# A change to a kernel

A Trainium2 kernel in raw Bass. Each change is traced through the code before it is run; then its result is given, and at the end why.

## The inputs

From the reference program:

~~~python
kernel_name = 'mk_xattn_ffn_d4_seqx_r8_530e8c'
~~~

The reference program's inputs, by name, type and shape:

~~~text
x: float32 [4, 256, 256]
itok_BxS_13_99985: int32 [4, 256]
ctx_2048: float32 [4, 256, 256]
L0_ffn_w1: float32 [682, 256]
L0_ffn_w3: float32 [682, 256]
L0_ffn_w2: float32 [256, 682]
L1_xattn_w: float32 [256]
L1_xattn_u: float32 [256]
L1_ffn_gate_weight: float32 [64, 256]
L1_ffn_inv_mapping: int32 [8, 8]
L1_ffn_mask_up_W: float32 [8, 256, 8]
L1_ffn_gate_W: float32 [8, 176, 256]
L1_ffn_gate_qa: float32 [8, 8, 8, 256]
L1_ffn_gate_qb: float32 [8, 8, 176, 8]
L1_ffn_gate_scale: float32 [8, 176]
L1_ffn_up_W: float32 [8, 176, 256]
L1_ffn_up_qa: float32 [8, 8, 8, 256]
L1_ffn_up_qb: float32 [8, 8, 176, 8]
L1_ffn_up_scale: float32 [8, 176]
L1_ffn_down_W: float32 [8, 256, 176]
L1_ffn_down_qa: float32 [8, 8, 8, 176]
L1_ffn_down_qb: float32 [8, 8, 256, 8]
L1_ffn_down_scale: float32 [8, 256]
L1_ffn_sh_gate_W: float32 [352, 256]
L1_ffn_sh_up_W: float32 [352, 256]
L1_ffn_sh_down_W: float32 [256, 352]
L2_xattn_Wq: float32 [256, 256]
L2_xattn_bq: float32 [256]
L2_xattn_Wkv: float32 [256, 512]
L2_xattn_bkv: float32 [512]
L2_xattn_Wp: float32 [256, 256]
L2_xattn_bp: float32 [256]
L2_ffn_w1: float32 [704, 256]
L2_ffn_w2: float32 [704, 256]
L2_ffn_w3: float32 [256, 704]
L3_xattn_Wq: float32 [256, 256]
L3_xattn_Wg: float32 [256, 256]
L3_xattn_bg: float32 [256]
L3_xattn_Wkv: float32 [512, 256]
L3_xattn_Wo: float32 [256, 256]
L3_ffn_gate_w: float32 [1024, 256]
L3_ffn_up_w: float32 [1024, 256]
L3_ffn_down_w: float32 [256, 1024]
~~~

## The kernel

This version passes the check below. Parts that the changes do not touch are left out, as marked.

~~~python
from contextlib import ExitStack
import math
import concourse.bass as bass
from concourse import mybir
ALU = mybir.AluOpType
ACT = mybir.ActivationFunctionType
AX = mybir.AxisListType
F32 = mybir.dt.float32
BF16 = mybir.dt.bfloat16
I32 = mybir.dt.int32
F32R = mybir.dt.float32r
P = 128
D = 256
KC = D // P
BATCH = 4
SEQ = 256
TOK = BATCH * SEQ
TT = TOK // P
HALF = 512
TH = TOK // HALF
TOKENS_PER_EXPERT = 12500 // 4
NF = 8
NK = 8
NR = 8
NE = NF * NK
TOP = 6
INNER = 176
REST = INNER - P
PACK = 64 + REST
GATES = NE + NF
SLOT_LOADED = 16 * 21
HEADS = 16
# ... lines 33 to 42 left out
def build(nc, a, out, stop=None):
# ... lines 44 to 47 left out
    with ExitStack() as ctx:
        def sb(name, shape, dt=F32):
            return ctx.enter_context(nc.sbuf_tensor(name, shape, dt))
        def sem(name):
            return ctx.enter_context(nc.semaphore(name))
        ps = ctx.enter_context(nc.psum_tensor("ps", [P, 8, 512], F32))
        x_t = sb("x_t", [P, KC, TOK])
        xn_t = sb("xn_t", [P, KC, TOK])
# ... lines 56 to 63 left out
        ident = sb("ident", [P, P])
# ... lines 65 to 128 left out
        gw_t = c([KC, NE])
# ... lines 130 to 137 left out
        esel = c([NE])
        gate_parts = c([2, TOK], F32R)
# ... lines 140 to 147 left out
        slots = []
        for _ in range(2):
            slots.append(dict(
                main=c([2, D]), rest=c([D]), qa=c([D]),
                d=c([KC, PACK + P]), dqa=c([PACK + P]), qb=c([P]), qb_rest=c([P]),
                s_main=c([2]), s_rest=c([1]), s_down=c([KC]),
# ... lines 154 to 167 left out
        rt = dict(mx=c([TT]), sum=c([TT]), e=c([TT, NE]), sc=c([TT, NE + 2]), top=c([TT, 8]),
                  mr=c([TT, NE + 2]), wd=c([TT, NE]), wdT=c([TOK]), fl=c([TT, NE]), fm=c([TT, NE]),
                  gmx=c([TT * NF]), gt=c([TT, GATES]))
        moe = dict(xe=xc[:, 0], s=xc[:, 1], h=sq[:, 0, :], pack=sq[:, 1, :], wr=act_buf[:, :, :], sr=hid_buf[:, :, :],
# ... lines 172 to 221 left out
        wt_l3 = [c([KC, H3]), c([KC, H3]), c([8, D])]
# ... lines 223 to 226 left out
        xn_tok = c([TT, D])
        xq_t = c([KC, TOK])
# ... lines 229 to 231 left out
        x_tok = c([TT, D])
        res = c([2, D])
        dve_step, act_step, pool_step = sem("dve_step"), sem("act_step"), sem("pool_step")
        const_ready = sem("const_ready")
        load = {n: sem("load_" + n) for n in ("ctx", "x", "tid", "l0", "l1", "mu", "wku", "inv", "moe0", "moe1",
                                               "l2x", "l2", "l3x", "bg", "l3")}
        turned, evac_act, evac_dve = sem("turned"), sem("evac_act"), sem("evac_dve")
        weights_fixed = sem("weights_fixed")
        x_ready = sem("x_ready")
        ln_mean, ln_xc, ln_sq, ln_var, ln_sd, ln_diag, ln_rows, xn_ready = (sem(n) for n in (
            "ln_mean", "ln_xc", "ln_sq", "ln_var", "ln_sd", "ln_diag", "ln_rows", "xn_ready"))
        hid_ready, act_ready, gated, hid_used, y_ready = (sem(n) for n in (
            "hid_ready", "act_ready", "gated", "hid_used", "y_ready"))
        xn_high, xn_low, hid_high, hid_low = (sem(n) for n in ("xn_high", "xn_low", "hid_high", "hid_low"))
        tern_part, tern_sum = sem("tern_part"), sem("tern_sum")
        mx_step = sem("mx_step")
        exp_in, exp_out = sem("exp_in"), sem("exp_out")
        rt_logits, rt_wd, rt_wdt, rt_wdt_sb, rt_flat, rt_gt, rt_gatest, rt_gates_sb = (sem(n) for n in (
            "rt_logits", "rt_wd", "rt_wdt", "rt_wdt_sb", "rt_flat", "rt_gt", "rt_gatest", "rt_gates_sb"))
        moe_masked, moe_fixed, moe_turn_a, moe_turn_d, moe_ev_act, moe_ev_dve, slots_clear = (sem(n) for n in (
            "moe_masked", "moe_fixed", "moe_turn_a", "moe_turn_d", "moe_ev_act", "moe_ev_dve", "slots_clear"))
        moe_xh, moe_xl, moe_high = sem("moe_xh"), sem("moe_xl"), sem("moe_high")
        (moe_mu, moe_wrm, moe_srm, moe_xe, moe_wr, moe_sr, moe_a, moe_aw, moe_h, moe_s, moe_sm, moe_hg, moe_ad,
         moe_awd, moe_y, moe_x) = (sem(n) for n in (
             "moe_mu", "moe_wrm", "moe_srm", "moe_xe", "moe_wr", "moe_sr", "moe_a", "moe_aw", "moe_h", "moe_s",
             "moe_sm", "moe_hg", "moe_ad", "moe_awd", "moe_y", "moe_x"))
        pj_ready, pj_used, v_ready, qk_split, head_turned, head_copied = (sem(n) for n in (
            "pj_ready", "pj_used", "v_ready", "qk_split", "head_turned", "head_copied"))
        vn_ready, vn_turned, v_copied = sem("vn_ready"), sem("vn_turned"), sem("v_copied")
        att_s, att_max, att_bias, att_exp, att_round, att_t, att_copied, att_o, att_o_used = (sem(n) for n in (
            "att_s", "att_max", "att_bias", "att_exp", "att_round", "att_t", "att_copied", "att_o",
            "att_o_used"))
        att_rz = sem("att_rz")
        ot_turned, ot_copied, att_done = sem("ot_turned"), sem("ot_copied"), sem("att_done")
        lx_kv, lx_min_r, lx_exp_r, lx_kf, lx_v, lx_sum, lx_bd = (sem(n) for n in (
            "lx_kv", "lx_min_r", "lx_exp_r", "lx_kf", "lx_v", "lx_sum", "lx_bd"))
        lx_qg, lx_qmin_r, lx_act, lx_qf, lx_att, lx_or, lx_x = (sem(n) for n in (
            "lx_qg", "lx_qmin_r", "lx_act", "lx_qf", "lx_att", "lx_or", "lx_x"))
        xt_turned, xt_copied, xq_ready, xq_turned, xq_copied = (sem(n) for n in (
            "xt_turned", "xt_copied", "xq_ready", "xq_turned", "xq_copied"))
        m_gu, m_act, m_mul, m_h, m_ht, m_htc, m_o, m_res = (sem(n) for n in (
            "m_gu", "m_act", "m_mul", "m_h", "m_ht", "m_htc", "m_o", "m_res"))
        stored = [sem("stored_even"), sem("stored_odd")]
        groups = []
        def turn_in(rows, nat, dst, wait, fixed):
            full = rows // P
            todo = [(r, 2) for r in range(0, full - 1, 2)]
# ... lines 279 to 283 left out
            for r0, ws in todo:
# ... lines 285 to 287 left out
                groups.append((turns, [(dst[:, :, r0:r0 + n], P, 0, 256, n)], wait, fixed))
        def turn_out(cols, nat, dst, wait, fixed):
            full = cols // P
            for c0 in range(0, full, 2):
# ... lines 292 to 294 left out
                groups.append((turns, [(dst[:, c0:c0 + n, :], P, 0, 256, 256)], wait, fixed))
            if cols % P:
                w = cols % P
                turns = [(w, P, r * P, nat[:, r, full * P:cols]) for r in range(KC)]
                groups.append((turns, [(dst[0:w, full:full + 1, :], w, 0, 256, 256)], wait, fixed))
# ... lines 300 to 304 left out
        def tokens_turned(nat, dst, wait):
# ... lines 306 to 357 left out
        def copy_out(eng, name, dve, part=None):
            for g in part_of(name, part):
# ... lines 360 to 362 left out
                for dst, m, col, step, n in groups[g][1]:
                    k = dst.shape[1]
                    src = ps[0:m, 6 + g % 2, col:col + k * step].rearrange("p (k n) -> p k n", k=k)[:, :, 0:n]
# ... lines 366 to 380 left out
        l1 = std_ffn("l1", wt_l1, H1)
# ... lines 382 to 389 left out
        LN = dict(l0x=0, l0=1, wkv=2, l1=3, l2x=4, l2=5, l3x=6, l3=7)
# ... lines 391 to 406 left out
        def _(sp):
            sp.dma_start(x_nat, a["x"].rearrange("b (c p) d -> p (b c) d", p=P)).then_inc(load["x"], 16)
            sp.dma_start(ctx_nat, a["ctx_2048"].rearrange("b (c p) d -> p (b c) d", p=P)).then_inc(load["ctx"], 16)
            sp.dma_start(tid, a["itok_BxS_13_99985"].rearrange("b s -> (b s)").partition_broadcast(P)
                         ).then_inc(load["tid"], 16)
            def rows_in(dst, src, s):
                full = src.shape[0] // P
                sp.dma_start(dst[:, 0:full, :], src[0:full * P, :].rearrange("(c p) d -> p c d", p=P)).then_inc(s, 16)
                if src.shape[0] % P:
                    sp.dma_start(dst[0:src.shape[0] % P, full, :], src[full * P:, :]).then_inc(s, 16)
# ... lines 417 to 420 left out
            sp.dma_start(gw_nat[0:NE, :], a["L1_ffn_gate_weight"]).then_inc(load["mu"], 16)
            for k in range(KC):
                sp.dma_start(mu_nat[:, k], a["L1_ffn_mask_up_W"][:, k * P:(k + 1) * P, :].rearrange("f p k -> p f k")
                             ).then_inc(load["mu"], 16)
            sp.dma_start(inv_row[0:NE], a["L1_ffn_inv_mapping"].rearrange("f k -> (f k)").partition_broadcast(NE)
                         ).then_inc(load["inv"], 16)
# ... lines 427 to 430 left out
            def load_slot(f, s):
                b = slots[s]
                done = load[f"moe{s}"]
                f1 = bass.ds(f, 1)
                def go(dst, src, columns=False):
                    sp.dma_start(dst, src, allow_slow_non_contiguous=columns).then_inc(done, 16)
# ... lines 437 to 479 left out
            sp.dma_start(att_small["bpp"], a["L2_xattn_bp"].rearrange("(k p) -> p k", p=P),
                             allow_slow_non_contiguous=True).then_inc(load["l2x"], 16)
            sp.wait_ge(x_ready, 2 * LN["l2"] + 2)
            for w, n in zip(lx_nat, ("L3_xattn_Wq", "L3_xattn_Wg", "L3_xattn_Wo", "L3_xattn_Wkv")):
                rows_in(w, a[n], load["l3x"])
            sp.dma_start(bg, a["L3_xattn_bg"].rearrange("(k p) -> p k", p=P),
                             allow_slow_non_contiguous=True).then_inc(load["bg"], 16)
# ... lines 487 to 493 left out
        def _(pool):
# ... lines 495 to 533 left out
            pool.wait_ge(x_ready, 2 * LN["wkv"] + 2)
# ... lines 535 to 541 left out
        def _(pe):
            def mm(o, l, r, start, stop):
                return pe.matmul(o, l, r, start=start, stop=stop)
            def ln_mean_of(name, h):
                L = LN[name]
                n = 2 * L + h
                pe.wait_ge(x_ready, 2 * L + (2 if name == "l1" else h + 1))
                if n:
                    pe.wait_ge(ln_xc, n)
                for k in range(KC):
                    last = mm(ps[:, ln_bank(name, h), :], mean_w[:, :], x_t[:, k, tok(h)], k == 0, k == KC - 1)
                last.then_inc(ln_mean, 1)
            def ln_var_of(name, h):
                n = 2 * LN[name] + h
                pe.wait_ge(ln_sq, n + 1)
                if n:
                    pe.wait_ge(xn_ready, n)
                for j in range(4):
                    for k in range(KC):
                        last = mm(ps[:, ln_bank(name, h) + 1, j:j + 1], sq[:, k, j * P:(j + 1) * P], mean_w[:, 0:1],
                                  k == 0, k == KC - 1)
                last.then_inc(ln_var, 1)
            def ln_rows_of(name, h):
                pe.wait_ge(ln_diag, 2 * LN[name] + h + 1)
                mm(ps[:, ln_bank(name, h) + 1, :], ones[:, :], rsd_diag[:, :, :].rearrange("p a b -> p (a b)"), True,
                   True).then_inc(ln_rows, 1)
            def ffn(s, between=None):
# ... lines 569 to 572 left out
                for h in range(TH):
# ... lines 574 to 576 left out
                    else:
                        pe.wait_ge(xn_ready, 2 * L + h + 1)
# ... lines 579 to 621 left out
            def ternary(n):
                pe.wait_ge(tern_part, n)
                if n == 1:
                    pe.wait_ge(xn_ready, 2)
                mm(ps[:, 7, 0:6], ones[:, :], tern_s[n - 1][:, 0:6], True, True).then_inc(tern_sum, 1)
# ... lines 627 to 633 left out
            ln_mean_of("l0x", 0)
            pe_turn(pe, "ctx")
            ln_var_of("l0x", 0)
            ln_rows_of("l0x", 0)
# ... lines 638 to 642 left out
            ln_mean_of("wkv", 1)
            ln_var_of("wkv", 1)
            ln_rows_of("wkv", 1)
            pe.wait_ge(xn_ready, 2 * LN["wkv"] + 2)
# ... lines 647 to 676 stand in the diff
            def turn_first(f, s):
                b = slots[s]
                pe.wait_ge(moe_fixed, f + 1)
                for k in range(KC):
                    turned(P, 1, k * P, b["qa"][:, k * P:(k + 1) * P])
                turned(PACK, 1, 320, b["dqa"][0:64, 0:PACK])
                turned(P, 1, 256, b["dqa"][0:64, PACK:]).then_inc(moe_turn_a, 1)
                for j in range(2):
                    for k in range(KC):
                        last = turned(P, 3, (2 * j + k) * P, b["main"][:, j, k * P:(k + 1) * P])
                last.then_inc(moe_turn_d, 1)
            def turn_second(f, s):
                b = slots[s]
                for k in range(KC):
                    turned(P, 1, k * PACK, b["rest"][0:PACK, k * P:(k + 1) * P])
                turned(P, 1, 256, b["qb"])
                turned(P, 1, 384, b["qb_rest"][0:PACK]).then_inc(moe_turn_a, 1)
                for k in range(KC):
                    turned(P, 3, k * P, b["d"][:, k, PACK:])
# ... lines 696 to 701 stand in the diff
                if h == 0:
                    pe.wait_ge(moe_masked, f + 1)
                    pe.wait_ge(moe_ev_act, f * 2 + 1)
                if not (isinstance(f, int) and n == 0):
                    pe.wait_ge(moe_sr, n)
                mm(ps[:, 7, :], rep_r[0:GATES, :], g[0], True, False)
                mm(ps[:, 7, :], rep_r[0:GATES, :], g[1], False, True).then_inc(moe_wrm, 1)
                for o in range(KC):
                    high, low = (mu_parts[0:GATES, j, o * P:(o + 1) * P] for j in range(2))
                    mm(ps[:, o, :], high, g[0], True, False)
                    mm(ps[:, o, :], high, g[1], False, False)
                    last = mm(ps[:, o, :], low, g[0], False, True)
# ... lines 714 to 716 left out
                mm(ps[:, 7, :], sc_rep_r[0:GATES, :], g[1], False, True).then_inc(moe_srm, 1)
# ... lines 718 to 724 left out
            def codes(f, s, h):
                n = f * 2 + h
                if h == 0:
                    pe.wait_ge(moe_ev_act, f * 2 + 1)
                    pe.wait_ge(moe_ev_dve, f * 2 + 1)
                pe.wait_ge(moe_xl, n + 1)
                in_parts(ps[:, 0, :], slots[s]["qaT"], h, True, True).then_inc(moe_a, 1)
            def inner(f, s, h, last_expert):
                n = f * 2 + h
                b, aw = slots[s], moe["aw"]
                if h == 0:
                    pe.wait_ge(moe_ev_act, f * 2 + 2)
                if h == 0:
                    pe.wait_ge(moe_ev_dve, f * 2 + 2)
                elif not last_expert:
                    pe.wait_ge(moe_ev_dve, f * 2 + 3)
# ... lines 741 to 744 left out
                mm(ps[:, 2, :], b["qbT"][0:64, :], aw[0:64, :], False, True).then_inc(moe_h, 1)
                mm(ps[:, 3, :], b["qbT"][64:128, :], aw[64:128, :], False, True).then_inc(moe_h, 1)
                mm(ps[0:PACK, 4, :], b["qb_restT"], aw, False, True).then_inc(moe_h, 1)
# ... lines 748 to 758 left out
            def result_second(f, s, h):
                n = f * 2 + h
                pe.wait_ge(moe_awd, n + 1)
                for o in range(KC):
                    last = mm(ps[:, 5 + o, :], slots[s]["packT"][0:PACK, o * P:(o + 1) * P], moe["pack"][0:PACK, :],
                              False, True)
                last.then_inc(moe_y, 1)
            def unit(f, s, h, final):
# ... lines 767 to 771 left out
                if not final:
                    pe.wait_ge(moe_xe, f * 2 + (h + 2))
                    (turn_first, turn_second)[h](f + 1, 1 - s)
                result_first(f, s, h)
# ... lines 776 to 787 stand in the diff
                for s in range(2):
                    for h in range(TH):
                        unit(pair * 2 + s, s, h, False)
            for f in (NF - 2, NF - 1):
                for h in range(TH):
                    unit(f, f % 2, h, f == NF - 1)
            pe.wait_ge(moe_x, 2 * NF + 1)
            ffn(l1, sums(2, 0))
            ln_mean_of("l2x", 1)
            pe.wait_ge(load["l2x"], 16 * 7)
            for n in range(2 * TT):
                t = n % TT
                src, w, row = (xn_t, wq2, bq_row) if n >= TT else (ctx_t, wkv2, bk_row)
# ... lines 801 to 803 left out
                if n == TT + TT // 2:
                    pe.wait_ge(xn_ready, 2 * LN["l2x"] + 2)
# ... lines 806 to 810 left out
                mm(o, ones[0:1, :], row, False, True).then_inc(pj_ready, 1)
# ... lines 812 to 819 left out
            for n in range(2 * HEADS):
                src = (k3, q3)[n // HEADS]
# ... lines 822 to 896 left out
            pe.wait_ge(x_ready, 2 * LN["l2"] + 2)
# ... lines 898 to 928 left out
            pe.wait_ge(xn_ready, 2 * LN["l3x"] + 2)
# ... lines 930 to 943 left out
            for b in range(BATCH):
                pe.wait_ge(lx_qf, b + 1)
                for j, w in enumerate((bd, dd)):
                    for m in range(KC):
                        last = mm(ps[:, 2 + j, m * SEQ:(m + 1) * SEQ], w[:, b, m, :], lx_q[:, b % 2, m, :], True, True)
# ... lines 949 to 951 left out
                pe_turn(pe, "l3", (b, BATCH))
                pe.wait_ge(lx_or, b + 1)
                if b:
                    pe.wait_ge(lx_x, b)
                for o in range(KC):
                    for k in range(KC):
                        last = mm(ps[:, 4, o * SEQ:(o + 1) * SEQ], lx_t[2][:, k, o * P:(o + 1) * P],
# ... lines 959 to 985 stand in the diff
                for k in range(KC):
                    for j in range(4):
                        t = 4 * h + j
# ... lines 989 to 1004 stand in the diff
                    pe.wait_ge(xq_copied, 4)
                for k in range(8):
                    last = pe.transpose(ps[:, 4 + k // 4, (k % 4) * P:(k % 4 + 1) * P],
                                        h_tok[:, t % 2, k * P:(k + 1) * P], ident[:, :])
                last.then_inc(m_ht, 1)
            def down(t):
                pe.wait_ge(m_htc, t + 1)
                if t:
                    pe.wait_ge(m_res, t)
                for k in range(8):
# ... lines 1015 to 1025 stand in the diff
        @block.scalar
        def _(act):
            def ln_sq_of(name, h):
                n = 2 * LN[name] + h
                act.wait_ge(ln_xc, n + 1)
# ... lines 1031 to 1033 left out
            def ln_sd_of(name, h):
                n = 2 * LN[name] + h
# ... lines 1036 to 1038 left out
            def ln_high(name, h):
                if name in SPLIT:
                    act.wait_ge(xn_ready, 2 * LN[name] + h + 1)
                    act.activation(xn_parts[name][0][:, :, tok(h)], xn_t[:, :, tok(h)], ACT.Copy).then_inc(xn_high, 1)
# ... lines 1043 to 1049 left out
            def ffn(s, func, scale=None):
                at = ln_steps(s["n"])
                for h in range(TH):
                    norm = INSIDE[s["name"]][h]
                    for i in range(s["n"]):
# ... lines 1055 to 1059 left out
                        act.activation(act_buf[0:r, u % 2, :], ps[0:r, 2 * (u % 2), :], func,
                                       scale=1.0 if scale is None else scale[0:r, :]).then_inc(act_ready, 1)
# ... lines 1062 to 1081 left out
            copy_out(act, "l1", False)
            copy_out(act, "small", False)
            for k in range(KC):
                for j, names in enumerate((("e1", "e2"), ("e3", "e4"))):
                    for i, nm in enumerate(names):
                        n = 4 * k + 2 * j + i
                        act.wait_ge(exp_in, n + 1)
                        act.activation(wk[nm], wk[nm], ACT.Exp).then_inc(exp_out, 1)
# ... lines 1090 to 1105 stand in the diff
                act.activation(b["qaT"][:, 0, :], ps[:, 1, 0:256], ACT.Copy)
                act.activation(b["dqa_restT"][0:PACK], ps[0:PACK, 1, 320:384], ACT.Copy)
                act.activation(b["dqaT"], ps[:, 1, 256:320], ACT.Copy).then_inc(moe_ev_act, 1)
            def copy_second(f, s):
                b = slots[s]
                act.wait_ge(moe_turn_a, f * 2 + 2)
# ... lines 1112 to 1117 stand in the diff
                act.activation(moe["wr"][:, h, :], ps[:, 7, :], ACT.Copy).then_inc(moe_wr, 1)
                act.wait_ge(moe_srm, n + 1)
                act.activation(moe["sr"][:, h, :], ps[:, 7, :], ACT.Copy).then_inc(moe_sr, 1)
            def x_high(f, s, h):
                act.wait_ge(moe_xe, f * 2 + (h + 1))
                act.activation(moe["xe_parts"][:, h, 0], moe["xe"], ACT.Copy).then_inc(moe_xh, 1)
            def unit(f, s, h, final):
                n = f * 2 + h
                act.wait_ge(moe_h, n * 3 + 1)
                act.activation(moe["s"][:, 0, :], ps[:, 2, :], ACT.Silu).then_inc(moe_s, 1)
                act.wait_ge(moe_h, n * 3 + 3)
                act.activation(moe["s"][64:PACK, 1, :], ps[0:REST, 4, :], ACT.Silu).then_inc(moe_s, 1)
                if not final or h == 0:
                    ahead = (f, s, 1) if h == 0 else (f + 1, 1 - s, 0)
                    spread(*ahead)
# ... lines 1133 to 1140 stand in the diff
                for s in range(2):
                    for h in range(TH):
                        unit(pair * 2 + s, s, h, False)
            for f in (NF - 2, NF - 1):
                for h in range(TH):
                    unit(f, f % 2, h, f == NF - 1)
            ffn(l1, ACT.Silu)
            ln_sq_of("l2x", 1)
            for n in range(2 * TT):
# ... lines 1150 to 1153 left out
                if n < TT:
                    act.activation(k_tok[:, t, :], ps[:, n % 4, 0:D], ACT.Copy).then_inc(pj_used, 1)
# ... lines 1156 to 1158 left out
            for n in range(2 * HEADS):
                if not head_by_dve(n):
# ... lines 1161 to 1163 left out
                    dst = (k_s, q_s)[n // HEADS]
# ... lines 1165 to 1176 left out
            def probs_copy(t, j):
                act.wait_ge(att_t, t * HEADS + (j + 1))
                act.activation(att_pt[:, j % 4].rearrange("p a b -> p (a b)"),
                               ps[:, 4 + j % 2, :].bitcast(BF16), ACT.Copy).then_inc(att_copied, 1)
# ... lines 1181 to 1202 left out
            for t in range(TT):
# ... lines 1204 to 1211 left out
                act.activation(lx_exp[:, t % 2, :], lx_min[:, t % 2, :], ACT.Exp).then_inc(lx_exp_r, 1)
            act.wait_ge(load["bg"], 16)
            for b in range(BATCH):
                act.wait_ge(lx_qmin_r, b + 1)
                act.activation(lx_qmin[:, b % 2], lx_qmin[:, b % 2], ACT.Exp).then_inc(lx_act, 1)
# ... lines 1217 to 1220 left out
                    last = act.activation(lx_gate[:, b % 2, o, :], ps[:, 1, o * SEQ:(o + 1) * SEQ], ACT.Sigmoid,
                                          bias=bg[:, o:o + 1])
                last.then_inc(lx_act, 1)
                copy_out(act, "l3", False, (b, BATCH))
# ... lines 1225 to 1230 stand in the diff
                act.activation(xq_t[:, k, tok(h)], ps[:, 4 + k, :], ACT.Copy).then_inc(xq_copied, 1)
            def gate_act(t):
                act.wait_ge(m_gu, 2 * t + 1)
                if t:
                    act.wait_ge(m_mul, t)
                act.activation(h_act.rearrange("p (a b) -> p a b", a=2), ps[:, 0:2, :], ACT.Silu).then_inc(m_act, 1)
            def hidden_copied(t):
# ... lines 1238 to 1240 left out
                act.activation(hq_t.rearrange("p a b -> p (a b)").rearrange("p (a b) -> p a b", a=2), ps[:, 4:6, :],
                               ACT.Copy).then_inc(m_htc, 1)
# ... lines 1243 to 1248 left out
        def _(dve):
# ... lines 1250 to 1255 left out
            TS, TTN, STT = dve.tensor_scalar, dve.tensor_tensor, dve.scalar_tensor_tensor
            def b3(v, n):
                return v.unsqueeze(2).to_broadcast([P, v.shape[1], n])
            def ln_xc_of(name, h):
                dve.wait_ge(ln_mean, 2 * LN[name] + h + 1)
                b = ln_bank(name, h)
                TTN(xc[:, h], x_t[:, :, tok(h)], ps[:, b:b + 1, :].to_broadcast([P, KC, HALF]), ALU.subtract
                    ).then_inc(ln_xc, 1)
            def ln_diag_of(name, h):
                n = 2 * LN[name] + h
                dve.wait_ge(ln_sd, n + 1)
                step(dve.reciprocal(rsd[:, h, :], sd[:, h, :]))
                if n:
                    dve.wait_ge(ln_rows, n)
                TTN(rsd_diag[:, :, :], ident[:, :].unsqueeze(1).to_broadcast([P, 4, P]),
                    rsd[:, h, :].unsqueeze(2).to_broadcast([P, 4, P]), ALU.mult).then_inc(ln_diag, 1)
            def ln_xn_of(name, h):
                dve.wait_ge(ln_rows, 2 * LN[name] + h + 1)
                b = ln_bank(name, h) + 1
                TTN(xn_t[:, :, tok(h)], xc[:, h], ps[:, b:b + 1, :].to_broadcast([P, KC, HALF]), ALU.mult
                    ).then_inc(xn_ready, 1)
            def layer_norm(name):
                for h in range(TH):
                    ln_xc_of(name, h)
                for h in range(TH):
                    ln_diag_of(name, h)
                    ln_xn_of(name, h)
# ... lines 1283 to 1287 left out
            def ln_low(name, h):
                if name in SPLIT:
                    dve.wait_ge(xn_high, 2 * SPLIT[name] + h + 1)
                    high, low = xn_parts[name]
                    TTN(low[:, :, tok(h)], xn_t[:, :, tok(h)], high[:, :, tok(h)], ALU.subtract).then_inc(xn_low, 1)
# ... lines 1293 to 1387 left out
            dve.wait_ge(load["tid"], 16)
# ... lines 1389 to 1405 left out
            dve.wait_ge(load["wku"], 32)
            W = wk
            for k in range(KC):
# ... lines 1409 to 1421 left out
                TTN(W["e2"], kk, o1, ALU.subtract).then_inc(dve_step, 1)
# ... lines 1423 to 1425 left out
                dve.sem_inc(exp_in, 2)
# ... lines 1427 to 1429 left out
                dve.sem_inc(exp_in, 2)
                dve.wait_ge(exp_out, 4 * k + 2)
# ... lines 1432 to 1437 left out
                dve.wait_ge(exp_out, 4 * k + 4)
                step(TTN(W["num"], W["e3"], p0, ALU.mult))
                step(TTN(W["den"], W["e3"], q0, ALU.mult))
                step(TTN(W["ev"], W["e4"], vv, ALU.mult))
                step(TTN(W["num"], W["num"], W["ev"], ALU.add))
                step(TTN(W["den"], W["den"], W["e4"], ALU.add))
# ... lines 1444 to 1449 stand in the diff
            dve.tensor_copy(rep_r[g], rep[g])
            dve.tensor_copy(sc_rep_r[g], sc_rep[g])
            step(dve.tensor_copy(mu_parts[g, 0], mu_t[g]))
            step(TTN(mu_parts[g, 1], mu_t[g], mu_parts[g, 0], ALU.subtract))
            dve.wait_ge(load["inv"], 16)
            iv = inv_f[0:NE]
            step(dve.tensor_copy(iv[:, 0, :], inv_row[0:NE]))
            step(TS(iv[:, 1, :], iv[:, 0, :], 0.0, float(NE), ALU.is_lt, ALU.mult))
            step(TTN(iv[:, 0, :], iv[:, 0, :], iv[:, 1, :], ALU.add))
# ... lines 1459 to 1470 stand in the diff
            step(TTN(R["sc"][:, :, 0:NE], R["e"], b3(R["sum"], NE), ALU.mult))
            step(dve.memset(R["sc"][:, :, NE:NE + 2], -1.0))
            for t in range(TT):
                step(dve.max(R["top"][:, t, :], R["sc"][:, t, 0:NE]))
# ... lines 1475 to 1477 left out
            STT(R["wd"], R["mr"][:, :, 0:NE], -2.0, R["sc"][:, :, 0:NE], ALU.is_equal, ALU.mult).then_inc(rt_wd, 1)
            dve.wait_ge(rt_flat, 1)
            fl, fm = (R[n].rearrange("p t (f k) -> p (t f) k", k=NK) for n in ("fl", "fm"))
            step(dve.tensor_copy(R["fl"], ps[:, 3, :].rearrange("p (t e) -> p t e", e=NE)))
            step(dve.tensor_reduce(R["gt"][:, :, NE:GATES], R["fl"].rearrange("p t (f k) -> p t f k", k=NK), AX.X, ALU.add))
            step(TS(R["fm"], R["fl"], 0.0, -1e9, ALU.is_equal, ALU.mult))
            step(TTN(R["fm"], R["fm"], R["fl"], ALU.add))
            step(dve.tensor_reduce(R["gmx"], fm, AX.X, ALU.max))
            step(TTN(fm, fm, b3(R["gmx"], NK), ALU.subtract))
            dve.sem_inc(exp_in, 1)
            dve.wait_ge(exp_out, 10)
            step(dve.tensor_reduce(R["gmx"], fm, AX.X, ALU.add))
            step(dve.reciprocal(R["gmx"], R["gmx"]))
            TTN(R["gt"][:, :, 0:NE].rearrange("p t (f k) -> p t f k", k=NK),
                R["fm"].rearrange("p t (f k) -> p t f k", k=NK),
                R["gmx"].rearrange("p (t f) -> p t f", f=NF).unsqueeze(3).to_broadcast([P, TT, NF, NK]),
                ALU.mult).then_inc(rt_gt, 1)
# ... lines 1495 to 1529 stand in the diff
                    dve.wait_ge(moe_xl, f * 2 + h)
                TTN(moe["xe"], ps[:, 0:2, :], xn_t[:, :, tok(h)], ALU.add).then_inc(moe_xe, 1)
            def x_low(f, s, h):
                dve.wait_ge(moe_xh, f * 2 + (h + 1))
                parts = moe["xe_parts"]
                TTN(parts[:, h, 1], moe["xe"], parts[:, h, 0], ALU.subtract).then_inc(moe_xl, 1)
            def weighted_codes(f, s, h):
# ... lines 1537 to 1539 left out
                TTN(moe["aw"], ps[:, 0, :], moe["wr"][:, h, :], ALU.mult).then_inc(moe_aw, 1)
# ... lines 1541 to 1550 left out
            def unit(f, s, h, final, round_):
# ... lines 1552 to 1561 left out
                TTN(v, ps[64:PACK, 4, :], M["sr"][64:PACK, h, :], ALU.mult).then_inc(moe_sm, 1)
                dve.wait_ge(moe_sm, n * 2 + 2)
                dve.wait_ge(moe_s, n * 2 + 2)
                TTN(v, v, M["s"][64:PACK, 1, :], ALU.mult).then_inc(moe_hg, 1)
# ... lines 1566 to 1572 left out
                if not final:
                    (copy_first, copy_second)[h](f + 1, 1 - s)
# ... lines 1575 to 1578 left out
                if round_ is not None:
                    mx_weights(n)
                dve.wait_ge(moe_y, n + 1)
                TTN(x_t[:, :, tok(h)], ps[:, 5:7, :], x_t[:, :, tok(h)], ALU.add).then_inc(moe_x, 1)
                if h == 1 and round_ is not None:
# ... lines 1584 to 1593 stand in the diff
            weighted_codes(0, 0, 0)
            with dve.Fori(0, NF // 2 - 1) as pair:
                for s in range(2):
                    for h in range(TH):
                        unit(pair * 2 + s, s, h, False, pair + 1)
            tern2 = ternary(w_l2, H2, tern_s[1], tern_tmp2, (load["l2"], 16 * 5), 2)
            tern2(0)
            for f in (NF - 2, NF - 1):
                for h in range(TH):
                    unit(f, f % 2, h, f == NF - 1, None)
                    tern2((f - NF + 2) * TH + h + 1)
# ... lines 1605 to 1613 left out
            for j, (src, s_, three_) in enumerate(((k_tok, A["sk"], k3),
# ... lines 1615 to 1629 left out
                else:
# ... lines 1631 to 1635 left out
                    TTN(o[:, :, 2, :], tmp, o[:, :, 1, :], ALU.subtract).then_inc(qk_split, 1)
# ... lines 1637 to 1646 left out
            TS(vn_t, v_t, ROUND, None, ALU.subtract).then_inc(vn_ready, 1)
            for n in range(2 * HEADS):
                if head_by_dve(n):
                    dve.wait_ge(head_turned, n + 1)
                    dve.wait_ge(head_copied, n)
                    dst = (k_s, q_s)[n // HEADS]
# ... lines 1653 to 1666 left out
            def rounding(t, j):
# ... lines 1668 to 1670 left out
                TS(att_p[:, j % 2, :], att_e[:, j % 2, :], ROUND, ROUND, ALU.add, ALU.subtract).then_inc(att_round, 1)
# ... lines 1672 to 1694 left out
            for n in range(4):
                h, k = divmod(n, 2)
                dve.wait_ge(ot_turned, n + 1)
                TS(o_t[:, k, tok(h)], ps[:, n, :], A["sv"][:, k:k + 1], None, ALU.mult).then_inc(ot_copied, 1)
# ... lines 1699 to 1716 left out
            for t in range(TT):
# ... lines 1718 to 1723 left out
                TS(lx_min[:, t % 2, :], ps[:, t % 2, 0:D], 0.0, None, ALU.min).then_inc(lx_min_r, 1)
# ... lines 1725 to 1747 left out
            for b in range(BATCH):
                dve.wait_ge(lx_att, b + 1)
                step(TS(lx_den, ps[:, 3, :].rearrange("p (k t) -> p k t", k=KC), 1e-6, None, ALU.add))
# ... lines 1751 to 1759 left out
                    query_features(b + 1)
                dve.wait_ge(y_ready, b + 1)
                xb = x_t[:, :, b * SEQ:(b + 1) * SEQ]
                TTN(xb, ps[:, 4, :].rearrange("p (k t) -> p k t", k=KC), xb, ALU.add).then_inc(lx_x, 1)
# ... lines 1764 to 1778 stand in the diff
            def product(t):
                h = h_tok[:, t % 2, :]
                dve.wait_ge(m_act, t + 1)
                dve.wait_ge(m_gu, 2 * t + 2)
                if t >= 2:
                    dve.wait_ge(m_ht, t - 1)
                TTN(h.rearrange("p (a b) -> p a b", a=2), ps[:, 2:4, :],
                    h_act.rearrange("p (a b) -> p a b", a=2), ALU.mult).then_inc(m_mul, 1)
                dve.wait_ge(m_mul, t + 1)
                mx_quant(h.rearrange("p (a b) -> p a b", b=MX_BLOCK), mxq[:, 0:H3], mx_s[:, 0, 0:32], mx_s[:, 1, 0:32], 32,
                         step).then_inc(m_h, 1)
            def result(t):
# ... lines 1791 to 1793 left out
                TTN(res[:, t % 2, :], ps[:, 6, 0:D], x_tok[:, t, :], ALU.add).then_inc(m_res, 1)
# ... lines 1795 to 1823 left out
~~~

## The check

Each version is built for the chip and then run in the instruction-level simulator with its race detector on. The run must end, and the outputs must be finite and agree with the reference within bounds. A version can fail by a data race, a semaphore race, a deadlock, NaN or inf, wrong values, a read of memory that it has not written, or a refusal by the build. The simulator fills memory that was never written with NaN and refuses most reads of bytes that still belong to an earlier tile.

## Change 1, to the kernel above

~~~diff
--- before.py
+++ after.py
@@ -647,30 +647,6 @@
             pe_turn(pe, "l1")
             pe_turn(pe, "small")
             evacuated(pe, marks["small"][1])
-            for h in range(TH):
-                ln_mean_of("l1", h)
-            for h in range(TH):
-                ln_var_of("l1", h)
-                ln_rows_of("l1", h)
-            pe.wait_ge(xn_ready, 2 * LN["l1"] + 2)
-            for t in range(TT):
-                for k in range(KC):
-                    last = mm(ps[:, 0, t * NE:(t + 1) * NE], xn_t[:, k, t * P:(t + 1) * P], gw_t[:, k, :],
-                              k == 0, k == KC - 1)
-            last.then_inc(rt_logits, 1)
-            pe.wait_ge(rt_wd, 1)
-            for t in range(TT):
-                last = pe.transpose(ps[0:NE, 1 + t // 4, (t % 4) * P:(t % 4 + 1) * P], rt["wd"][:, t, :], ident[:, :])
-            last.then_inc(rt_wdt, 1)
-            pe.wait_ge(rt_wdt_sb, 1)
-            for t in range(TT):
-                last = mm(ps[:, 3, t * NE:(t + 1) * NE], rt["wdT"][0:NE, t * P:(t + 1) * P], esel[0:NE, :], True, True)
-            last.then_inc(rt_flat, 1)
-            pe.wait_ge(rt_gt, 1)
-            for t in range(TT):
-                last = pe.transpose(ps[0:GATES, 1 + t // 4, (t % 4) * P:(t % 4 + 1) * P], rt["gt"][:, t, :], ident[:, :])
-            last.then_inc(rt_gatest, 1)
-            pe.wait_ge(rt_gates_sb, 1)
             def turned(m, bank, col, src):
                 n = src.shape[0]
                 return pe.transpose(ps[0:m, bank, col:col + n], src, ident[0:n, 0:n])
@@ -696,6 +672,36 @@
                 for k in range(KC):
                     last = turned(PACK, 3, 256 + k * P, b["d"][:, k, 0:PACK])
                 last.then_inc(moe_turn_d, 1)
+            for h in range(TH):
+                ln_mean_of("l1", h)
+            turn_first(0, 0)
+            for h in range(TH):
+                ln_var_of("l1", h)
+                ln_rows_of("l1", h)
+            pe.wait_ge(xn_ready, 2 * LN["l1"] + 2)
+            for t in range(TT):
+                for k in range(KC):
+                    last = mm(ps[:, 0, t * NE:(t + 1) * NE], xn_t[:, k, t * P:(t + 1) * P], gw_t[:, k, :],
+                              k == 0, k == KC - 1)
+            last.then_inc(rt_logits, 1)
+            pe.wait_ge(moe_ev_act, 1)
+            pe.wait_ge(moe_ev_dve, 1)
+            turn_second(0, 0)
+            pe.wait_ge(moe_ev_act, 2)
+            pe.wait_ge(moe_ev_dve, 2)
+            pe.wait_ge(rt_wd, 1)
+            for t in range(TT):
+                last = pe.transpose(ps[0:NE, 1 + t // 4, (t % 4) * P:(t % 4 + 1) * P], rt["wd"][:, t, :], ident[:, :])
+            last.then_inc(rt_wdt, 1)
+            pe.wait_ge(rt_wdt_sb, 1)
+            for t in range(TT):
+                last = mm(ps[:, 3, t * NE:(t + 1) * NE], rt["wdT"][0:NE, t * P:(t + 1) * P], esel[0:NE, :], True, True)
+            last.then_inc(rt_flat, 1)
+            pe.wait_ge(rt_gt, 1)
+            for t in range(TT):
+                last = pe.transpose(ps[0:GATES, 1 + t // 4, (t % 4) * P:(t % 4 + 1) * P], rt["gt"][:, t, :], ident[:, :])
+            last.then_inc(rt_gatest, 1)
+            pe.wait_ge(rt_gates_sb, 1)
             def correction(f, s, h):
                 n = f * 2 + h
                 g = [masked[0:GATES, s, j, tok(h)] for j in range(2)]
@@ -776,12 +782,6 @@
                 if not final or h == 0:
                     codes(*ahead)
                 result_second(f, s, h)
-            turn_first(0, 0)
-            pe.wait_ge(moe_ev_act, 1)
-            pe.wait_ge(moe_ev_dve, 1)
-            turn_second(0, 0)
-            pe.wait_ge(moe_ev_act, 2)
-            pe.wait_ge(moe_ev_dve, 2)
             correction(0, 0, 0)
             codes(0, 0, 0)
             with pe.Fori(0, NF // 2 - 1) as pair:
@@ -959,27 +959,24 @@
                                   lx_o[:, b % 2, k, :], k == 0, k == KC - 1)
                 last.then_inc(y_ready, 1)
             evacuated(pe, marks["l3"][1])
+            def tokens_turned_back(src, h, done=None):
+                for k in range(KC):
+                    if done is not None:
+                        pe.wait_ge(*done(2 * h + k))
+                    for j in range(4):
+                        t = 4 * h + j
+                        last = pe.transpose(ps[:, 2 * h + k, j * P:(j + 1) * P], src[:, k, t * P:(t + 1) * P],
+                                            ident[:, :])
+                    last.then_inc(xt_turned, 1)
             for h in range(TH):
                 ln_mean_of("l3", h)
             for h in range(TH):
                 ln_var_of("l3", h)
                 ln_rows_of("l3", h)
-            pe.wait_ge(xn_ready, 2 * LN["l3"] + 2)
+                pe.wait_ge(xn_ready, 2 * LN["l3"] + h + 1)
+                tokens_turned_back(xn_t, h)
             for h in range(TH):
-                for k in range(KC):
-                    n = 2 * h + k
-                    for j in range(4):
-                        t = 4 * h + j
-                        last = pe.transpose(ps[:, n, j * P:(j + 1) * P], xn_t[:, k, t * P:(t + 1) * P], ident[:, :])
-                    last.then_inc(xt_turned, 1)
-            for h in range(TH):
-                for k in range(KC):
-                    n = 2 * h + k
-                    pe.wait_ge(xt_copied, n + 1)
-                    for j in range(4):
-                        t = 4 * h + j
-                        last = pe.transpose(ps[:, n, j * P:(j + 1) * P], x_t[:, k, t * P:(t + 1) * P], ident[:, :])
-                    last.then_inc(xt_turned, 1)
+                tokens_turned_back(x_t, h, lambda n: (xt_copied, n + 1))
             pe.wait_ge(xt_copied, 8)
             def tokens_quantised(h):
                 pe.wait_ge(xq_ready, h + 1)
@@ -989,16 +986,18 @@
                         last = pe.transpose(ps[:, 4 + k, j * P:(j + 1) * P], xn_tok[:, t, k * P:(k + 1) * P],
                                             ident[:, :])
                     last.then_inc(xq_turned, 1)
-            def gate_up(t):
-                if t:
-                    pe.wait_ge(m_mul, t)
-                pe.wait_ge(xq_copied, 2 * (t // 4) + 2)
-                for j in range(2):
-                    for c2_ in range(2):
-                        for k in range(KC):
-                            last = mm(ps[:, 2 * j + c2_, :], xq_t[:, k, t * P:(t + 1) * P],
-                                      wt_l3[j][:, k, c2_ * 512:(c2_ + 1) * 512], k == 0, k == KC - 1)
-                    last.then_inc(m_gu, 1)
+            def gate_up(t, steps):
+                if steps[0] == 0:
+                    if t:
+                        pe.wait_ge(m_mul, t)
+                    pe.wait_ge(xq_copied, 2 * (t // 4) + 2)
+                for i in steps:
+                    j, c2_ = divmod(i, 2)
+                    for k in range(KC):
+                        last = mm(ps[:, i, :], xq_t[:, k, t * P:(t + 1) * P],
+                                  wt_l3[j][:, k, c2_ * 512:(c2_ + 1) * 512], k == 0, k == KC - 1)
+                    if c2_:
+                        last.then_inc(m_gu, 1)
             def hidden_turned(t):
                 pe.wait_ge(m_h, t + 1)
                 if t == 0:
@@ -1015,11 +1014,12 @@
                     last = mm(ps[:, 6, 0:D], hq_t[:, k, :], wt_l3[2][:, k, :], k == 0, k == 7)
                 last.then_inc(m_o, 1)
             tokens_quantised(0)
-            gate_up(0)
+            gate_up(0, range(4))
             tokens_quantised(1)
             for t in range(1, TT):
-                gate_up(t)
+                gate_up(t, range(3))
                 hidden_turned(t - 1)
+                gate_up(t, (3,))
                 down(t - 1)
             hidden_turned(TT - 1)
             down(TT - 1)
@@ -1090,16 +1090,6 @@
             for h in range(TH):
                 ln_sq_of("l1", h)
                 ln_sd_of("l1", h)
-            act.wait_ge(exp_in, 9)
-            act.activation(rt["e"], rt["e"], ACT.Exp).then_inc(exp_out, 1)
-            act.wait_ge(rt_wdt, 1)
-            act.activation(rt["wdT"][0:NE, :].rearrange("p (a b) -> p a b", a=2), ps[0:NE, 1:3, :], ACT.Copy
-                           ).then_inc(rt_wdt_sb, 1)
-            act.wait_ge(exp_in, 10)
-            act.activation(rt["fm"], rt["fm"], ACT.Exp).then_inc(exp_out, 1)
-            act.wait_ge(rt_gatest, 1)
-            act.activation(gate_parts[0:GATES, 0, :].rearrange("p (a b) -> p a b", a=2), ps[0:GATES, 1:3, :],
-                           ACT.Copy).then_inc(rt_gates_sb, 1)
             def copy_first(f, s):
                 b = slots[s]
                 act.wait_ge(moe_turn_a, f * 2 + 1)
@@ -1112,6 +1102,18 @@
                 act.activation(b["restT"][:, 0, :], ps[:, 1, 0:KC * PACK], ACT.Copy)
                 act.activation(b["qbT"], ps[:, 1, 256:384], ACT.Copy)
                 act.activation(b["qb_restT"], ps[:, 1, 384:384 + PACK], ACT.Copy).then_inc(moe_ev_act, 1)
+            copy_first(0, 0)
+            copy_second(0, 0)
+            act.wait_ge(exp_in, 9)
+            act.activation(rt["e"], rt["e"], ACT.Exp).then_inc(exp_out, 1)
+            act.wait_ge(rt_wdt, 1)
+            act.activation(rt["wdT"][0:NE, :].rearrange("p (a b) -> p a b", a=2), ps[0:NE, 1:3, :], ACT.Copy
+                           ).then_inc(rt_wdt_sb, 1)
+            act.wait_ge(exp_in, 10)
+            act.activation(rt["fm"], rt["fm"], ACT.Exp).then_inc(exp_out, 1)
+            act.wait_ge(rt_gatest, 1)
+            act.activation(gate_parts[0:GATES, 0, :].rearrange("p (a b) -> p a b", a=2), ps[0:GATES, 1:3, :],
+                           ACT.Copy).then_inc(rt_gates_sb, 1)
             def spread(f, s, h):
                 n = f * 2 + h
                 act.wait_ge(moe_wrm, n + 1)
@@ -1133,8 +1135,6 @@
                     x_high(*ahead)
                 if not final:
                     (copy_first, copy_second)[h](f + 1, 1 - s)
-            copy_first(0, 0)
-            copy_second(0, 0)
             spread(0, 0, 0)
             x_high(0, 0, 0)
             with act.Fori(0, NF // 2 - 1) as pair:
@@ -1225,6 +1225,11 @@
             for h in range(TH):
                 ln_sq_of("l3", h)
                 ln_sd_of("l3", h)
+            for n in range(4, 8):
+                h, k = divmod(n - 4, 2)
+                act.wait_ge(xt_turned, n + 1)
+                act.activation(x_tok[:, 4 * h:4 * h + 4, k * P:(k + 1) * P],
+                               ps[:, n - 4, :].rearrange("p (t d) -> p t d", t=4), ACT.Copy).then_inc(xt_copied, 1)
             for n in range(4):
                 h, k = divmod(n, 2)
                 act.wait_ge(xq_turned, n + 1)
@@ -1444,6 +1449,33 @@
                 step(dve.reciprocal(W["den"], W["den"]))
                 step(TTN(W["num"], W["num"], W["den"], ALU.mult))
                 TTN(xx, xx, W["num"], ALU.add).then_inc(x_ready, 1)
+            def fold_scales(f, s, round_):
+                b = slots[s]
+                dve.wait_ge(load[f"moe{s}"], round_ * SLOT_LOADED + SLOT_LOADED)
+                for j in range(2):
+                    v = b["qb"][:, 64 * j:64 * j + 64]
+                    TS(v, v, b["s_main"][:, j:j + 1], None, ALU.mult)
+                v = b["qb_rest"][0:PACK]
+                TS(v, v, b["s_rest"][0:PACK], None, ALU.mult)
+                v = b["d"][:, :, 0:64]
+                TTN(v, v, b["s_down"].unsqueeze(2).to_broadcast([P, KC, 64]), ALU.mult).then_inc(moe_fixed, 1)
+            def copy_first(f, s):
+                b = slots[s]
+                dve.wait_ge(moe_turn_d, f * 2 + 1)
+                dve.tensor_copy(b["mainT"][:, 0, :], ps[:, 3, :]).then_inc(moe_high, 1)
+                dve.wait_ge(moe_high, f + 1)
+                TTN(b["mainT"][:, 1, :], ps[:, 3, :], b["mainT"][:, 0, :], ALU.subtract)
+                dve.wait_ge(moe_ev_act, f * 2 + 1)
+                TTN(b["qaT"][:, 1, :], ps[:, 1, 0:256], b["qaT"][:, 0, :], ALU.subtract).then_inc(moe_ev_dve, 1)
+            def copy_second(f, s):
+                b = slots[s]
+                dve.wait_ge(moe_turn_d, f * 2 + 2)
+                dve.tensor_copy(b["dT"], ps[:, 3, 0:256])
+                dve.tensor_copy(b["packT"][0:PACK], ps[0:PACK, 3, 256:512])
+                dve.wait_ge(moe_ev_act, f * 2 + 2)
+                TTN(b["restT"][:, 1, :], ps[:, 1, 0:KC * PACK], b["restT"][:, 0, :], ALU.subtract
+                    ).then_inc(moe_ev_dve, 1)
+            fold_scales(0, 0, 0)
             layer_norm("l1")
             dve.wait_ge(*copied(marks["small"][1] - 1))
             g = slice(0, GATES)
@@ -1459,12 +1491,14 @@
             step(TS(iv[:, 2, :], iv[:, 0, :], 0.0, float(NE - 1), ALU.max, ALU.min))
             dve.wait_ge(const_ready, 1)
             step(TS(esel[0:NE, :], iv[:, 2, :], e_col[0:NE, :], None, ALU.is_equal))
+            copy_first(0, 0)
             dve.wait_ge(rt_logits, 1)
             lg = ps[:, 0, :].rearrange("p (t e) -> p t e", e=NE)
             R = rt
             step(dve.tensor_reduce(R["mx"], lg, AX.X, ALU.max))
             step(TTN(R["e"], lg, b3(R["mx"], NE), ALU.subtract))
             dve.sem_inc(exp_in, 1)
+            copy_second(0, 0)
             dve.wait_ge(exp_out, 9)
             step(dve.tensor_reduce(R["sum"], R["e"], AX.X, ALU.add))
             step(dve.reciprocal(R["sum"], R["sum"]))
@@ -1495,35 +1529,9 @@
             dve.wait_ge(rt_gates_sb, 1)
             step(TTN(gate_parts[0:GATES, 1, :].rearrange("p (a b) -> p a b", a=2), ps[0:GATES, 1:3, :],
                      gate_parts[0:GATES, 0, :].rearrange("p (a b) -> p a b", a=2), ALU.subtract))
-            def fold_scales(f, s, round_):
-                b = slots[s]
-                dve.wait_ge(load[f"moe{s}"], round_ * SLOT_LOADED + SLOT_LOADED)
-                for j in range(2):
-                    v = b["qb"][:, 64 * j:64 * j + 64]
-                    TS(v, v, b["s_main"][:, j:j + 1], None, ALU.mult)
-                v = b["qb_rest"][0:PACK]
-                TS(v, v, b["s_rest"][0:PACK], None, ALU.mult)
-                v = b["d"][:, :, 0:64]
-                TTN(v, v, b["s_down"].unsqueeze(2).to_broadcast([P, KC, 64]), ALU.mult).then_inc(moe_fixed, 1)
             def mask_gates(f, s):
                 TS(masked[0:GATES, s], gate_parts[0:GATES], group_mask[0:GATES, bass.ds(f, 1)], None, ALU.mult
                    ).then_inc(moe_masked, 1)
-            def copy_first(f, s):
-                b = slots[s]
-                dve.wait_ge(moe_turn_d, f * 2 + 1)
-                dve.tensor_copy(b["mainT"][:, 0, :], ps[:, 3, :]).then_inc(moe_high, 1)
-                dve.wait_ge(moe_high, f + 1)
-                TTN(b["mainT"][:, 1, :], ps[:, 3, :], b["mainT"][:, 0, :], ALU.subtract)
-                dve.wait_ge(moe_ev_act, f * 2 + 1)
-                TTN(b["qaT"][:, 1, :], ps[:, 1, 0:256], b["qaT"][:, 0, :], ALU.subtract).then_inc(moe_ev_dve, 1)
-            def copy_second(f, s):
-                b = slots[s]
-                dve.wait_ge(moe_turn_d, f * 2 + 2)
-                dve.tensor_copy(b["dT"], ps[:, 3, 0:256])
-                dve.tensor_copy(b["packT"][0:PACK], ps[0:PACK, 3, 256:512])
-                dve.wait_ge(moe_ev_act, f * 2 + 2)
-                TTN(b["restT"][:, 1, :], ps[:, 1, 0:KC * PACK], b["restT"][:, 0, :], ALU.subtract
-                    ).then_inc(moe_ev_dve, 1)
             def corrected(f, s, h):
                 dve.wait_ge(moe_mu, f * 2 + (h + 1))
                 if not (isinstance(f, int) and f * 2 + h == 0):
@@ -1584,10 +1592,7 @@
                     fold_scales(f + 2, s, round_)
             dve.sem_inc(moe_x, 1)
             dve.wait_ge(load["l3"], 16 * 3)
-            fold_scales(0, 0, 0)
             mask_gates(0, 0)
-            copy_first(0, 0)
-            copy_second(0, 0)
             fold_scales(1, 1, 0)
             corrected(0, 0, 0)
             x_low(0, 0, 0)
@@ -1764,15 +1769,17 @@
                 if b % 2:
                     dve.wait_ge(lx_x, b + 1)
                     dve.sem_inc(x_ready, 1)
-            layer_norm("l3")
-            for n in range(8):
-                h, k = divmod(n % 4, 2)
-                dve.wait_ge(xt_turned, n + 1)
-                dst = (xn_tok, x_tok)[n // 4]
-                dve.tensor_copy(dst[:, 4 * h:4 * h + 4, k * P:(k + 1) * P],
-                                ps[:, n % 4, :].rearrange("p (t d) -> p t d", t=4)).then_inc(xt_copied, 1)
-            dve.wait_ge(xt_copied, 8)
             for h in range(TH):
+                ln_xc_of("l3", h)
+            for h in range(TH):
+                ln_diag_of("l3", h)
+                ln_xn_of("l3", h)
+                for k in range(KC):
+                    n = 2 * h + k
+                    dve.wait_ge(xt_turned, n + 1)
+                    dve.tensor_copy(xn_tok[:, 4 * h:4 * h + 4, k * P:(k + 1) * P],
+                                    ps[:, n, :].rearrange("p (t d) -> p t d", t=4)).then_inc(xt_copied, 1)
+                dve.wait_ge(xt_copied, 2 * h + 2)
                 mx_quant(xn_tok[:, 4 * h:4 * h + 4, :].rearrange("p t (a b) -> p (t a) b", b=MX_BLOCK),
                          mxq[:, 0:4 * D], mx_s[:, 0, 0:32], mx_s[:, 1, 0:32], 32, step).then_inc(xq_ready, 1)
                 dve.wait_ge(xq_ready, h + 1)
~~~

### Trace

1. The hunks in order.
   - PE: the l1 norm and routing block moves below `turn_first`/`turn_second`. `turn_first(0, 0)` now sits between the l1 means and variances, and `turn_second(0, 0)` follows `rt_logits`. Banks 0 to 3; `moe_turn_a/d`, `moe_ev_act/dve`, `rt_*`.
   - PE: the same two turns and their waits leave the place before `correction(0, 0, 0)`.
   - PE l3: `tokens_turned_back`; half 0 of `xn_t` is turned before the variance of half 1. Banks 0 to 3, `xt_turned`, `xt_copied`.
   - PE: `gate_up(t, steps)` is split so that bank 3 is filled after `hidden_turned(t - 1)`. `m_gu`.
   - ACT: `copy_first/second(0, 0)` move before the `exp_in` 9 wait.
   - ACT l3: four new copies of banks 0 to 3 into `x_tok`, each with an increment of `xt_copied`.
   - DVE: `fold_scales(0, 0, 0)` goes before `layer_norm("l1")`, and `copy_first/second` go around the logits.
   - DVE l3: the norm is unrolled by halves, only `xn_tok` is copied, and the wait is `xt_copied` at `2 * h + 2`.

2. Could the early expert turns deadlock? DVE finishes the x update (`x_ready` 8), then `fold_scales` waits for `load["moe0"]` at 336 and raises `moe_fixed` to 1. PE has issued mean h=0, and mean h=1 needs `ln_xc` at 7, which DVE gives after the fold. PE then meets `moe_fixed` 1, raises `moe_turn_a` and `moe_turn_d` to 1, and goes on to `ln_var_of`. ACT does `ln_sq`/`ln_sd`, then `copy_first` on `moe_turn_a` 1, giving `moe_ev_act` 1. DVE `copy_first` takes `moe_turn_d` 1 and `moe_ev_act` 1, giving `moe_ev_dve` 1.

3. PE issues the logits (bank 0, `rt_logits`) and waits for both evacuations at 1. `turn_second` brings `moe_turn_a/d` to 2. ACT `copy_second` raises `moe_ev_act` to 2. DVE sends `exp_in` 9 before `copy_second`, while ACT reaches its `exp_in` 9 wait only after its own `copy_second`. Neither waits on the other in a circle. The slot-load calls on SP are left out, so what gates load 336 is not visible.

4. Are banks 1 and 3 free at the early turns? PE passed `x_ready` 8 before the first l1 mean, so DVE reads behind that point are complete. Turn groups use `6 + g % 2`. The body of `ln_bank` is left out. If it gave l1 bank 0 or 2, `ln_rows_of`, which writes bank `ln_bank(name, h) + 1`, would overwrite the turned data. The wait `xn_ready` 2 in `ternary` before bank 7 hints at high banks, but does not settle it. Later reuse of banks 1 to 3 by the `rt["wd"]` transposes stands behind `pe.wait_ge(moe_ev_act, 2)` and `pe.wait_ge(moe_ev_dve, 2)`, which closes that side.

5. Moved names: `fold_scales`, `copy_first` and `copy_second` are defined before their first calls on each engine, and the later calls use f+1 or f+2, so `moe_fixed`, `moe_high` and the evacuation counts still run 1, 2, 3. `fold_scales(1, 1, 0)` remains the second increment of `moe_fixed`.

6. Now l3. PE turns `xn_t` half 0 into banks 0 and 1 after `xn_ready` 15 (LN 7, so 14 + 1), making `xt_turned` 2. DVE copies n=0 and n=1, so `xt_copied` is 2, and `dve.wait_ge(xt_copied, 2)` holds it until they have landed. ACT cannot add anything yet, since its first new copy needs `xt_turned` 5. DVE quantises half 0, then runs `ln_diag_of`/`ln_xn_of` for half 1, making `xn_ready` 16.

7. PE turns half 1 of `xn_t` into banks 2 and 3 (`xt_turned` 3, 4), then enters `tokens_turned_back(x_t, 0, ...)`. The waits there are `xt_copied` at 1 and at 2. Both are already met, because the count is 2 as step 6 shows. So PE fills banks 0 and 1 with `x_t` at once and brings `xt_turned` to 5 and 6 without waiting for the DVE copies n=2 and n=3.

8. Can another increment meet the next wait? PE for n=2 waits `xt_copied` at 3, meant as "DVE has copied bank 2". DVE n=2 needs `xt_turned` 3 and copies bank 2 on its own queue. ACT n=4 needs `act.wait_ge(xt_turned, 5)`, then copies bank 0 and does `.then_inc(xt_copied, 1)` on the same semaphore. From 2, either increment makes 3. Nothing printed orders the ACT copy of bank 0 after the DVE copy of bank 2; the Trainium skill's architecture page says each engine has its own instruction stream and synchronises only through semaphores.

9. Does that matter at bank 2? If ACT's n=4 supplies the 3, PE transposes `x_t` into bank 2 while DVE may still read it: wrong data or a bank collision. Likewise 4 may come from DVE n=2 plus ACT n=4, or from ACT n=4 and n=5, without DVE n=3 done on bank 3.

10. Does the DVE wait suffer as well? For h=1 it is `dve.wait_ge(xt_copied, 4)`, meant to prove its own n=2 and n=3 landed before `mx_quant` reads `xn_tok`. ACT's n=4 and n=5 can supply both missing counts. The skill's Vector engine page states that a same-engine read after write is not made safe by the pipeline drain, so that wait was needed. In the old code DVE alone incremented `xt_copied`, in n order, so each count had one meaning. That property is gone.

11. `pe.wait_ge(xt_copied, 8)` needs all eight increments and is unambiguous. `x_tok` reaches DVE through that wait and later PE work.

12. `gate_up`: for t=1, steps 0 to 2 follow `m_mul` 1; i=1 increments `m_gu` to 3. `hidden_turned(0)` waits `m_h` 1, which DVE raises from `m_gu` 2, already issued. Then i=3 makes `m_gu` 4, and `product(1)` needs 4. At t=7 the counts are 15 and 16. Bank 3 is guarded by the same `m_mul` t. No cycle arises.

13. Operands: the new ACT copies read fp32 PSUM and write SBUF, which that engine may do; the 4 by 128 shapes agree on both sides.

14. Weighing: the visible expert and `gate_up` reorderings close, and `ln_bank` and the SP loads stay unseen. The `xt_copied` fault rests on printed lines only: two engines increment it without mutual order while PE (3, 4) and DVE (4) wait on intermediate values. With likely timings DVE may still win, but the waits are satisfiable by different increments on any schedule. The forecast is a semaphore race in l3, with the PSUM overlap on banks 2 and 3 as its consequence.

Verdict before the run: it fails with a semaphore race (chance of passing: 7 in 100).

### Result

The version failed with a semaphore race.

~~~text
SemaphoreRace: Activation (I-4867) increments semaphore 217:xt_copied from 4 to 5 and is not ordered after PE (I-3495)'s wait for it >= 3, which can be met by DVE (I-6872) (incremented it to 3) and also by this update: on hardware the wait may pass after either.
~~~

## Trying a fix

Step 8 found it: Activation's increment of `xt_copied` (4 to 5) can meet PE's wait at 3 in place of DVE's. A repair can make that count DVE's alone: ACT's four copies get their own semaphore, and PE's wait at 8 becomes 4 on that one.

~~~diff
--- before.py
+++ after.py
@@ -268,4 +268,5 @@
         lx_qg, lx_qmin_r, lx_act, lx_qf, lx_att, lx_or, lx_x = (sem(n) for n in (
             "lx_qg", "lx_qmin_r", "lx_act", "lx_qf", "lx_att", "lx_or", "lx_x"))
+        x_tok_copied = sem("x_tok_copied")
         xt_turned, xt_copied, xq_ready, xq_turned, xq_copied = (sem(n) for n in (
             "xt_turned", "xt_copied", "xq_ready", "xq_turned", "xq_copied"))
@@ -978,5 +979,5 @@
             for h in range(TH):
                 tokens_turned_back(x_t, h, lambda n: (xt_copied, n + 1))
-            pe.wait_ge(xt_copied, 8)
+            pe.wait_ge(x_tok_copied, 4)
             def tokens_quantised(h):
                 pe.wait_ge(xq_ready, h + 1)
@@ -1230,5 +1231,5 @@
                 act.wait_ge(xt_turned, n + 1)
                 act.activation(x_tok[:, 4 * h:4 * h + 4, k * P:(k + 1) * P],
-                               ps[:, n - 4, :].rearrange("p (t d) -> p t d", t=4), ACT.Copy).then_inc(xt_copied, 1)
+                               ps[:, n - 4, :].rearrange("p (t d) -> p t d", t=4), ACT.Copy).then_inc(x_tok_copied, 1)
             for n in range(4):
                 h, k = divmod(n, 2)
~~~

Only DVE now raises `xt_copied`, to 4, so PE's waits at 1 to 4 and DVE's at 2 and 4 have one meaning. PE has passed 4 before its wait for `x_tok_copied` at 4, which frees banks 0 to 3 for `gate_up`. One more semaphore should fit below 256, since `xt_copied` is number 217. The remaining risk is a hidden fault around `ln_bank` or aliased space, whose lines are left out. Chance of passing: 88 in 100.

The patched version passed the check.

The run confirms that a separate semaphore for ACT's four copies clears the reported race and that no other fault fails this check; nothing was run on a chip. It is a cure: DVE alone raises `xt_copied`, and the early turns and ACT's copies keep their overlap. It gives up one more semaphore. DVE's wait at 4 before `mx_quant` is mended by the same edit. No run tested the other hunks alone.

## Why change 1 failed

For a wait for at least a count, an increment that the wait did not count is safe when ordered after that wait, or after the increments that it counted. ACT's first update in l3 has neither order. The rule is the one that the message applies. In the kernel before the change, one DVE loop made all eight increments in n order, so a count named a copy.

A chip could be harmed (not run): engines synchronise only through semaphores, as step 8 notes, so PE could overwrite bank 2 or 3 while DVE reads it; the Trainium skill's PSUM page describes such a collision as an error with wrong data.

The trace in hindsight. Step 8 decided it. These counts hold: `xt_turned` 2, 4, 6; `xt_copied` 2 after half 0; DVE's wait for 4 in step 10; `m_gu` 3 and 4 in step 12, 15 and 16 at t=7. One detail of step 4 is false, without effect on the verdict: the `rt["wd"]` transposes write banks 1 and 2 only, and bank 3 is rewritten by the `esel` matmuls, behind the same waits. Step 10's DVE wait at 4 is another exposed wait; the message does not name it, and in the patched version it is no longer exposed. Step 4 rested on the left-out `ln_bank`, step 3 on the left-out slot loads. The passing run, which keeps the early expert turns, settles both doubts for the simulator's check only.

To carry over. When part of a loop of copies moves to another engine, check each intermediate wait on the shared semaphore: it still proves the copies that it counts only if every other increment is ordered after the wait or after the increments that the wait counts. Moved copies without such an order need a cure, such as their own semaphore or a wait that gives them that order.
